# A change to a kernel

A Trainium2 kernel in raw Bass. Each change is traced through the code before it is run; then its result is given, and at the end why.

## The inputs

The reference program's inputs, by name, type and shape:

~~~text
x: float32 [8, 100, 512]
ctx_2048: float32 [8, 361, 512]
itok_BxS_0_1023: int32 [8, 100]
mask_BxS2_ik0: int32 [8, 361]
mask_BxS2_ff1: float32 [8, 361]
L0_xattn_W_kvc: float32 [512, 128]
L0_xattn_W_dq: float32 [512, 192]
L0_xattn_W_uq: float32 [192, 2048]
L0_xattn_W_qr: float32 [192, 1024]
L0_xattn_W_uk: float32 [128, 2048]
L0_xattn_W_kr: float32 [128, 64]
L0_xattn_W_uv: float32 [128, 2048]
L0_xattn_W_o: float32 [2048, 512]
L0_ffn_router_w: float32 [512, 8]
L0_ffn_gate_up_w: float32 [8, 512, 512]
L0_ffn_down_w: float32 [8, 256, 512]
L0_ffn_shared_gate_w: float32 [512, 256]
L0_ffn_shared_up_w: float32 [512, 256]
L0_ffn_shared_down_w: float32 [256, 512]
L1_xattn_Wq: float32 [512, 512]
L1_xattn_bq: float32 [512]
L1_xattn_Wk: float32 [512, 512]
L1_xattn_bk: float32 [512]
L1_xattn_Wv: float32 [512, 512]
L1_xattn_bv: float32 [512]
L1_xattn_Wo: float32 [512, 512]
L1_xattn_bo: float32 [512]
L1_xattn_ln_gamma: float32 [512]
L1_xattn_ln_beta: float32 [512]
L1_xattn_residual_scale: float32 []
L1_ffn_w1: float32 [2048, 512]
L1_ffn_w2: float32 [512, 2048]
L2_xattn_Wq: float32 [512, 512]
L2_xattn_bq: float32 [512]
L2_xattn_Wk: float32 [512, 512]
L2_xattn_bk: float32 [512]
L2_xattn_Wv: float32 [512, 512]
L2_xattn_bv: float32 [512]
L2_xattn_Wo: float32 [512, 512]
L2_xattn_bo: float32 [512]
L2_ffn_w_gate_up: float32 [4096, 512]
L2_ffn_w_down: float32 [512, 2048]
L3_xattn_Wq: float32 [512, 512]
L3_xattn_bq: float32 [512]
L3_xattn_Wk: float32 [512, 512]
L3_xattn_bk: float32 [512]
L3_xattn_Wv: float32 [512, 512]
L3_xattn_bv: float32 [512]
L3_xattn_Wqf: float32 [64, 32]
L3_xattn_Wkf: float32 [64, 32]
L3_xattn_Wo: float32 [512, 512]
L3_xattn_bo: float32 [512]
L3_ffn_topk_idx: int32 [2, 256, 4]
L3_ffn_topk_weight: float32 [2, 256, 4]
L3_ffn_gate_weight: float32 [16, 352, 512]
L3_ffn_up_weight: float32 [16, 352, 512]
L3_ffn_down_weight: float32 [16, 512, 352]
~~~

## The kernel

This version passes the check below. Parts that the changes do not touch are left out, as marked.

~~~python
from contextlib import ExitStack
import concourse.bass as bass
import numpy as np
from concourse import mybir
ALU = mybir.AluOpType
ACT = mybir.ActivationFunctionType
AX = mybir.AxisListType
F32 = mybir.dt.float32
F32R = mybir.dt.float32r
BF16 = mybir.dt.bfloat16
I32 = mybir.dt.int32
P = 128
D = 512
KD = D // P
B, S = 8, 100
T = B * S
HALF = T // 2
# ... lines 18 to 20 left out
class Core:
    SHARED, SET_SIZES = 39, (68, 45)
    def __init__(self, nc, ctx, stages):
        self.nc, self.ctx, self.sems = nc, ctx, {}
        self.holders = [nc.alloc_semaphore(name=f"held_{n}") for n in range(self.SHARED + sum(self.SET_SIZES))]
# ... lines 26 to 29 left out
    def sem(self, name):
        if name not in self.sems:
            owner = name.split("_")[0] if name.split("_")[0] in self.stages else "shared"
            n, size = self.used[owner], self.SHARED
            self.used[owner] += 1
            if owner != "shared":
                parity = self.stages[owner] % 2
                size, at = self.SET_SIZES[parity], self.first_of(parity) + n
            else:
                at = n
            assert n < size, f"too many semaphores for {owner}"
            number = self.holders[at].num
            self.nc.release_semaphore(self.holders[at])
            self.sems[name] = self.holders[at] = self.nc.alloc_semaphore(name=name, num=number)
        return self.sems[name]
# ... lines 45 to 61 left out
def wait(engine, semaphore, value):
    if isinstance(value, int) and value <= 0:
        return
    engine.wait_ge(semaphore, value)
def product(pe, outs, weight_hi, weight_lo, moving, first, last):
    n = len(outs)
    for i in range(n):
        pe.matmul(outs[i], weight_hi, moving[i][0], start=first, stop=False)
        pe.matmul(outs[i], weight_hi, moving[i][1], start=False, stop=False)
    for i in range(n):
        mm = pe.matmul(outs[i], weight_lo, moving[i][0], start=False, stop=last)
    return mm
# ... lines 74 to 77 left out
        self.before, self.groups_before = number * B, number * (B // self.GROUP)
# ... lines 79 to 100 left out
    def deviation(self, act, g):
        c, cut = self.c, slice(g * self.GROUP, (g + 1) * self.GROUP)
        act.wait_ge(c.sem("ln_moments"), self.before + (g + 1) * self.GROUP)
        act.activation(c.ln_std[0:S, cut], c.ln_moments[0:S, cut, 1], ACT.Sqrt, bias=c.eps[0:S, 0:1]).then_inc(
            c.sem("ln_std"), 1)
# ... lines 106 to 112 left out
    def normalise(self, act, b):
        c = self.c
        act.wait_ge(c.sem("ln_shift"), self.groups_before + b // self.GROUP + 1)
        if b >= self.ring and self.last_rows is None:
            act.wait_ge(c.sem("ln_back"), self.backs_before + b - self.ring + 1)
        c.apart(act)
        act.activation(self.row(b), self.bank(b)[0:S, :], ACT.Identity, bias=c.ln_shift[0:S, b:b + 1],
                       scale=c.ln_inverse[0:S, b:b + 1]).then_inc(c.sem("ln_rows"), 1)
    def back(self, pe, b):
        c = self.c
        pe.wait_ge(c.sem("ln_rows"), self.before + b + 1)
        for k in range(KD):
            mm = pe.transpose(self.bank(b)[:, k * S:(k + 1) * S], self.row(b)[:, k * P:(k + 1) * P], c.identity[0:S, 0:S])
        mm.then_inc(c.sem("ln_back"), 1)
    def high(self, act, b):
        c = self.c
        act.wait_ge(c.sem("ln_back"), self.backs_before + b + 1)
        act.activation(c.xn_hi[:, :, b * S:(b + 1) * S], self.bank(b)[:, 0:KD * S].rearrange("p (k s) -> p k s", k=KD),
                       ACT.Copy).then_inc(c.sem("ln_xn_hi"), 1)
    def low(self, dve, b):
        c = self.c
        dve.wait_ge(c.sem("ln_xn_hi"), self.splits_before + b + 1)
        dve.tensor_tensor(c.xn_lo[:, :, b * S:(b + 1) * S], self.bank(b)[:, 0:KD * S].rearrange("p (k s) -> p k s", k=KD),
                          c.xn_hi[:, :, b * S:(b + 1) * S], ALU.subtract).then_inc(c.sem("ln_xn_lo"), 1)
    def wait_low(self, pe, batches):
        pe.wait_ge(self.c.sem("ln_xn_lo"), self.splits_before + batches)
    def root_table(self, act):
        act.wait_ge(self.c.sem("constants"), 2)
        act.activation(self.c.ln_spare[:, 0:1], self.c.eps[:, 0:1], ACT.Sqrt)
def wait_for_input(c, pe, st, batches=B):
    st.norm.wait_low(pe, min(batches, st.norm.batches))
# ... lines 144 to 150 left out
def half_back(n, pe, h):
    for b in half(n, h):
        n.back(pe, b)
# ... lines 154 to 165 left out
def half_act(n, act, h, between=None):
    if not n.split:
        return half_rows(n, act, h)
    pairs = half(n, h)[::2]
    for b in pairs:
        n.deviation(act, b // 2)
        if b > pairs[0]:
            n.high(act, b - 2)
            n.high(act, b - 1)
            if between:
                between()
        n.normalise(act, b)
        n.normalise(act, b + 1)
    n.high(act, pairs[-1])
    n.high(act, pairs[-1] + 1)
# ... lines 181 to 207 left out
    def __init__(self, name, index, chunks, blocks, tokens, scale, slabs_at, experts=0):
# ... lines 209 to 211 left out
        self.slabs_at, self.experts = slabs_at, experts
# ... lines 213 to 471 left out
    first = 1 if st.scale != "none" else 0
# ... lines 473 to 538 left out
class RoutedFfn(Ffn):
    ROUTED, TOP = 8, 2
    INNER, SLAB = 256, 3072
    TILES, ROWS = 20, 3
    ROUND = 1.5 * 2.0 ** 23
    def s(self, name):
        return self.c.sem(f"{self.name}_{name}")
# ... lines 546 to 565 left out
        at = np.cumsum([0, *widths])
# ... lines 567 to 603 left out
        at = self.slabs_at + 6 * e
# ... lines 605 to 608 left out
        at = self.slabs_at + 6 * self.ROUTED
# ... lines 610 to 780 left out
        before = None
# ... lines 782 to 851 left out
        e, step = self.ROUTED, self.s("ranking")
# ... lines 853 to 878 left out
        g, k, e, step = B, self.TOP, self.ROUTED, self.s("ranking")
# ... lines 880 to 935 left out
        e, t, step, done = self.ROUTED, self.TILES, self.s("ranking"), self.s("tables")
# ... lines 937 to 955 left out
    def dve(self, c, dve):
# ... lines 957 to 987 left out
        def sums(h):
            dve.wait_ge(self.s(f"sum_landed{h}"), 32)
            for x in range(2):
                first, second = (self.sum[:, k, 4 * h + 2 * x:4 * h + 2 * x + 2, :] for k in range(2))
# ... lines 992 to 1003 left out
class ChosenFfn:
    NAMES, TILES, PLACES = 4, 31, 32
# ... lines 1006 to 1012 left out
        self.slabs_at, self.experts = slabs_at, experts
        self.groups, self.slabs_each = tokens // P, 3 * blocks
    def s(self, name):
        return self.c.sem(f"{self.name}_{name}")
# ... lines 1017 to 1032 left out
        at = np.cumsum([0, e, P, self.PLACES, g, 1, P])
# ... lines 1034 to 1057 left out
        sp.dma_start(self.constants[:, :], c.a["places"]).then_inc(c.sem("names_landed"), 16)
# ... lines 1059 to 1065 left out
        g, k, e, step = self.groups, self.NAMES, self.experts, c.sem("places")
# ... lines 1067 to 1087 left out
        g, e, step, bank = self.groups, self.experts, c.sem("places"), c.psum[:, 7, :]
# ... lines 1089 to 1101 left out
    def early_places(self, c, dve):
        g, k, e, step = self.groups, self.NAMES, self.experts, c.sem("places")
        flat, tiles = self.products, self.PLACES
# ... lines 1105 to 1152 left out
        dve.wait_ge(step, 29)
# ... lines 1154 to 1161 stand in the diff
        hits, ids = self.tile_values[:, :, 0, :], self.tile_values[:, :, 1, :]
        dve.tensor_tensor(hits, self.own_tile[:, :].unsqueeze(2).broadcast_to([P, n, tiles]),
                          self.tile_ids.unsqueeze(1).broadcast_to([P, n, tiles]), ALU.is_equal).then_inc(step, 1)
        dve.wait_ge(step, 31)
        dve.tensor_tensor(hits, hits, self.counts_once[:, :].unsqueeze(2).broadcast_to([P, n, tiles]), ALU.mult).then_inc(
# ... lines 1167 to 1170 left out
                              ALU.mult).then_inc(c.sem("table_parts"), 1)
# ... lines 1172 to 1177 stand in the diff
        dve.tensor_scalar(self.rows_f[:, :], bank[:, tiles:2 * tiles], 0.5, self.beyond, ALU.is_lt, ALU.mult).then_inc(step, 1)
        dve.wait_ge(step, 33)
        dve.scalar_tensor_tensor(self.rows_f[:, :], bank[:, tiles:2 * tiles], -1.0, self.rows_f[:, :], ALU.add,
# ... lines 1181 to 1184 left out
        dve.tensor_tensor(over, self.ends[:, :].unsqueeze(1).broadcast_to([P, tiles, e]),
                          self.tile_ids.unsqueeze(2).broadcast_to([P, tiles, e]), ALU.is_le).then_inc(step, 1)
# ... lines 1187 to 1193 left out
    def table_pe(self, c, pe):
        n, tiles = self.groups * self.NAMES, self.PLACES
        pe.wait_ge(c.sem("table_parts"), 2 + self.groups)
        for x in range(n):
            mm = pe.matmul(c.psum[:, 5, 0:2 * tiles], self.lane_hits[:, x, :],
                           self.tile_values[:, x, :, :].rearrange("p x t -> p (x t)"), start=x == 0, stop=x == n - 1)
        mm.then_inc(c.sem("table_units"), 1)
# ... lines 1201 to 1203 left out
    def load_gate_up(self, c, sp, t, at):
# ... lines 1205 to 1207 left out
        sp.dma_start(self.gate_up[:, q, 0:wide * 512].rearrange("p (a n) -> p a n", a=wide),
                     c.slabs[bass.DynSlice(at, wide), :, :].rearrange("a p n -> p a n")).then_inc(landed, 16)
        sp.dma_start(self.gate_up[:, q, wide * 512:wide * 512 + left],
                     c.slabs[bass.DynSlice(at + wide, 1), :, 0:left].rearrange("a p n -> p (a n)")).then_inc(landed, 16)
# ... lines 1212 to 1381 left out
class Attention:
# ... lines 1383 to 1390 left out
        self.places = ([self.K_AT + j for j in range(4)] + [self.V_AT + j for j in range(4)]
                       + [self.Q_AT + j for j in range(4)] + [self.Q_AT + j for j in range(4)])
# ... lines 1393 to 1396 left out
        self.w_hi, self.w_lo = (c.sb(own, n + x, [P, 12, 512], F32R) for x in ("_w_hi", "_w_lo"))
        self.out_raw = c.sb(own, n + "_out_raw", [P, 2, 512])
        self.ctx_hi, self.ctx_lo = (c.sb(own, n + x, [P, 2, KD, CP], F32R) for x in ("_ctx_hi", "_ctx_lo"))
# ... lines 1400 to 1403 left out
        self.ctx_raw = c.sb(own, n + "_ctx_raw", [P, KD, CP])
# ... lines 1405 to 1418 left out
    def s(self, name):
        return self.c.sem(f"{self.name}_{name}")
# ... lines 1421 to 1428 left out
    def slab(self, c, sp, i):
        sp.dma_start(self.raw(i), c.slabs[self.slabs_at + i, :, :]).then_inc(self.landed(i)[0], 16)
# ... lines 1431 to 1437 left out
    def sync(self, c, sp):
# ... lines 1439 to 1451 left out
        def body(b, q, more, two_more):
            if two_more:
                sp.wait_ge(self.s("ctx_split"), b + 2)
                sp.dma_start(self.ctx_raw[:, :, :], c.a["ctx"][bass.DynSlice(b + 2, 1), :, :, :].rearrange(
                    "a p k t -> p (a k) t") if not isinstance(b, int) else c.a["ctx"][b + 2, :, :, :]).then_inc(
                        self.s("ctx_landed"), 16)
            self.sync_batch(c, sp, b)
            if isinstance(b, int) and b == 0:
                for i in (14, 15):
                    sp.wait_ge(self.s("w_split"), i - 1)
                    self.slab(c, sp, i)
# ... lines 1463 to 1475 left out
    def pool(self, c, pool):
# ... lines 1477 to 1483 left out
        def body(b, q, more, two_more):
            if two_more:
                self.split_context(pool, b + 2, q)
            if isinstance(b, int) and b == 0:
                for i in range(13, 16):
                    self.split_weight(pool, i)
# ... lines 1490 to 2030 left out
        def low(m, i):
            dve.wait_ge(self.s("o_hi"), i + 1)
            dve.tensor_tensor(c.xn_lo[:, m, tokens_of(b)], self.o[:, m % 2, :], c.xn_hi[:, m, tokens_of(b)],
                              ALU.subtract).then_inc(self.s("o_lo"), 1)
# ... lines 2035 to 2075 left out
        step = self.s("mask_steps")
# ... lines 2077 to 2163 left out
class LinearAttention(Attention):
    EARLY_UNITS = ()
    EPS = 1e-8
    PAIRS = HEADS // 2
# ... lines 2168 to 2188 left out
        at = 1536 + (m % 2 * 2 + x) * 384
# ... lines 2190 to 2330 left out
        i, step, bank = b * 4 + m, self.s("norm_steps"), 4 + m % 2
# ... lines 2332 to 2346 left out
class BitFfn:
# ... lines 2348 to 2355 left out
    def s(self, name):
        return self.c.sem(f"{self.name}_{name}")
# ... lines 2358 to 2424 left out
    def pe(self, c, pe):
# ... lines 2426 to 2437 left out
        def first():
            turn_x_whole(0)
            pe.wait_ge(self.s("w_whole"), KD)
        def body(i, before, now, after):
# ... lines 2442 to 2487 left out
    def act(self, c, act):
# ... lines 2489 to 2494 left out
        def first():
# ... lines 2496 to 2499 left out
        def body(i, before, now, after):
# ... lines 2501 to 2532 left out
    def dve(self, c, dve):
# ... lines 2534 to 2558 left out
        def body(i, before, now, after):
# ... lines 2560 to 2584 left out
        def first():
# ... lines 2586 to 2608 left out
class LatentAttention:
# ... lines 2610 to 2612 left out
    PAIRS = HEADS // 2
    KVC, KR = 3, 4
    RAW = 3
    FIRST = 4
    LAST = FIRST + 3 * PAIRS
    def __init__(self, name, index, slabs_at):
        self.name, self.index, self.slabs_at = name, index, slabs_at
    def s(self, name):
        return self.c.sem(f"{self.name}_{name}")
    def buffers(self, c, own):
        n, self.c = self.name, c
        self.q_rot = c.sb(own, n + "_q_rot", [P, self.PAIRS, T])
        self.q_latent = c.sb(own, n + "_q_latent", [P, self.HEADS - 4, T])
        self.w_hi, self.w_lo = (c.sb(own, n + x, [P, 5, 512], F32R) for x in ("_w_hi", "_w_lo"))
        self.w_raw = c.sb(own, n + "_w_raw", [P, self.RAW, 512])
# ... lines 2628 to 2631 left out
        with ExitStack() as late:
            self.out_w_hi, self.out_w_lo = (c.sb(late, n + x, [P, 2, 2, D], F32R) for x in ("_out_w_hi", "_out_w_lo"))
            self.o_hi, self.o_lo = (c.sb(late, n + x, [P, 2, 2, T], F32R) for x in ("_o_hi", "_o_lo"))
        for st in c.early:
            st.scratch(self.q_latent[:, 8:12, :].rearrange("p m t -> p (m t)"))
        self.ql_hi, self.ql_lo = (c.sb(own, n + x, [P, self.HEADS, S], F32R) for x in ("_ql_hi", "_ql_lo"))
# ... lines 2638 to 2643 stand in the diff
        self.l_turned = c.sb(own, n + "_l_turned", [P, 2, 3, P])
# ... lines 2645 to 2659 left out
    def q_latent_of(self, c, head):
        if isinstance(head, int):
            return c.xn[:, head, :] if head < 4 else self.q_latent[:, head - 4, :]
        return self.q_latent[:, bass.DynSlice(head - 4, 1), :].rearrange("p a t -> p (a t)")
    def steps(self, engine, body):
        body(0, 0, True)
        body(1, 1, True)
        with engine.Fori(1, self.PAIRS // 2 - 1) as i:
            body(i * 2, 0, True)
            body(i * 2 + 1, 1, True)
        body(self.PAIRS - 2, 0, True)
        body(self.PAIRS - 1, 1, False)
    def slab_landed(self, engine, n, j=0):
        engine.wait_ge(self.s(f"w_landed{n % 3}"), (j + n // 3 + 1) * 16)
# ... lines 2674 to 2677 left out
    def sync(self, c, sp):
        def slab(n, j=0):
            if not isinstance(j, int) or n + 3 * j >= 3:
                sp.wait_ge(self.s("w_split"), j * 3 + n - 2)
# ... lines 2682 to 2693 stand in the diff
                    slab(first + x, j)
            return body
        self.steps(sp, step(self.FIRST))
        sp.wait_ge(self.s("ctx_split"), 1)
        sp.dma_start(self.ctx_raw[:, :, :], c.a["ctx"][1, :, :, :]).then_inc(self.s("ctx_landed"), 16)
        def batch(b, q, more, two_more):
            if two_more:
                sp.wait_ge(self.s("ctx_split"), b + 2)
                sp.dma_start(self.ctx_raw[:, :, :], c.a["ctx"][bass.DynSlice(b + 2, 1), :, :, :].rearrange(
                    "a p k t -> p (a k) t") if not isinstance(b, int) else c.a["ctx"][b + 2, :, :, :]).then_inc(
                        self.s("ctx_landed"), 16)
        batches(sp, batch)
        self.steps(sp, step(self.LAST))
# ... lines 2707 to 2730 stand in the diff
        pool.tensor_copy(self.ids_f[:, :], self.ids[:, :]).then_inc(self.s("ids_f"), 1)
# ... lines 2732 to 2736 left out
        def batch(b, q, more, two_more):
            for m in range(4):
# ... lines 2739 to 2741 left out
                    self.low_latent_queries(c, pool, b + 1, m)
# ... lines 2743 to 2749 stand in the diff
            self.s("ctx_split"), 1)
# ... lines 2751 to 2756 left out
    def make_mask(self, c, pool, b, q):
        out, early, step = self.outside[:, q, :], self.early_enough, self.s("mask_steps")
# ... lines 2759 to 2761 left out
        pool.tensor_scalar(early, self.distance[:, :], 0.0, None, ALU.is_le).then_inc(step, 1)
        pool.tensor_scalar(out, self.distance[:, :], -float(self.LOOKBACK), None, ALU.is_ge).then_inc(step, 1)
        pool.wait_ge(step, b * 3 + 2)
        pool.tensor_tensor(out, out, early, ALU.mult).then_inc(step, 1)
# ... lines 2766 to 2768 left out
    def pe(self, c, pe):
        for b in range(B):
# ... lines 2771 to 2796 stand in the diff
                    at = (x * 2 + k) * P
                    uq = slice(k * P, (k + 1) * P)
                    mm = product(pe, [c.psum[:, 4, at:at + P]], self.w_hi[:, x, uq], self.w_lo[:, x, uq],
                                 [(self.w_hi[:, x, uk], self.w_lo[:, x, uk])], True, True)
            mm.then_inc(self.s("fused_units"), 1)
            pe.wait_ge(self.s("w_split"), j * 3 + self.FIRST + 3)
            wait(pe, self.s("rot_read"), j * 2)
            for x in range(2):
                for k in range(2):
                    w = slice((x * 2 + k) * P, (x * 2 + k + 1) * P)
                    mm = product(pe, [c.psum[:, 2 * x + h, 0:HALF] for h in range(2)], self.w_hi[:, 2, w],
# ... lines 2808 to 2814 stand in the diff
                    wait(pe, self.s("ql_copied"), j * 2)
                for k in range(2):
                    w = slice(k * P, (k + 1) * P)
# ... lines 2818 to 2823 stand in the diff
        for m in range(4):
            self.pe_piece(c, pe, 0, 0, m)
# ... lines 2826 to 2838 stand in the diff
            pe.wait_ge(self.s("out_w_lo"), j + 1)
            pe.wait_ge(self.s("o_lo"), j + 1)
# ... lines 2841 to 2852 left out
        def last_unit(h, m):
            j, u = self.PAIRS - 1, h * KD + m
            pe.wait_ge(self.s("added"), j * 4 + max(u - 3, 0))
            for x in range(2):
                w = slice(m * P, (m + 1) * P)
                mm = product(pe, [c.psum[:, u % 4, 0:HALF]], self.out_w_hi[:, j % 2, x, w], self.out_w_lo[:, j % 2, x, w],
# ... lines 2859 to 2867 stand in the diff
            wait(pe, self.s("l_turned"), b * 2)
# ... lines 2869 to 2906 left out
    def pe_batch(self, c, pe, b, q, more):
        turned = self.turned(c)
        for m in range(4):
            i = b * 4 + m
            wait(pe, self.s("turned_01"), i)
            for pair in range(2):
                pe.wait_ge(self.s("normalised"), i * 4 + 2 * pair + 2)
                for t, (a, z) in enumerate(KEY_TILES):
                    if pair == 0 and t == 2:
                        wait(pe, self.s("o_copied"), i)
# ... lines 2917 to 2922 left out
            if m < 3:
# ... lines 2924 to 2929 stand in the diff
                pe.wait_ge(self.s("l_turned"), b * 2 + 2)
            for t, (a, z) in enumerate(KEY_TILES):
                mm = pe.matmul(c.psum[:, 6, 0:4 * S], self.l_turned[0:z - a, q, t, :], turned[0:z - a, t, :],
# ... lines 2933 to 2953 stand in the diff
                self.s("fused_hi"), 1)
            if more:
                for x in range(3):
                    if x == 2:
                        act.wait_ge(self.s("rot_units"), j * 2 + 2)
                    high(x, self.FIRST + 3 + x, j)
            for x in range(2):
                act.wait_ge(self.s("ql_units"), j * 2 + x + 1)
                act.activation(self.q_latent_of(c, j * 2 + x).rearrange("p (h t) -> p h t", h=2),
                               c.psum[:, 4 + 2 * x:6 + 2 * x, 0:HALF], ACT.Copy).then_inc(self.s("ql_copied"), 1)
# ... lines 2964 to 2970 left out
        act.wait_ge(self.s("ql_copied"), self.HEADS)
# ... lines 2972 to 2974 left out
        batches(act, lambda b, q, more, two_more: self.act_batch(c, act, b, q, more, two_more))
# ... lines 2976 to 2983 stand in the diff
            if not isinstance(j, int) or j:
                act.wait_ge(self.s("out_units"), j * 4)
            if more:
                split_output(j + 1, 1 - q)
# ... lines 2988 to 2997 stand in the diff
    def act_context(self, act, b):
        act.wait_ge(self.s("ctx_landed"), (b + 1) * 16)
        act.wait_ge(self.s("piece0"), b)
        act.activation(self.ctx_hi[:, :, :], self.ctx_raw[:, :, :], ACT.Copy).then_inc(self.s("ctx_hi"), 1)
# ... lines 3002 to 3015 left out
    def queries_of(self, c, b, m):
        t, heads, pairs = tokens_of(b), slice(4 * m, 4 * m + 4), slice(2 * m, 2 * m + 2)
        return [(c.xn[:, :, t] if m == 0 else self.q_latent[:, 4 * m - 4:4 * m, t],
                 self.ql_hi[:, heads, :], self.ql_lo[:, heads, :]),
                (self.q_rot[:, pairs, t], self.qr_hi[:, pairs, :], self.qr_lo[:, pairs, :])]
# ... lines 3021 to 3031 stand in the diff
            act.activation(self.probs[:, g, :], self.probs[:, g, :], ACT.Exp, bias=self.lowest[:, g:g + 1],
                           scale=-1.0, accum_out=self.total[:, g:g + 1]).then_inc(self.s("exps"), 1)
    def act_batch(self, c, act, b, q, more, two_more):
        turned = self.turned(c)
        for m in range(4):
# ... lines 3037 to 3040 left out
            if more:
                act.wait_ge(self.s("s_units"), i * 2 + 2)
                self.act_queries(c, act, b + 1, m)
# ... lines 3044 to 3049 stand in the diff
            c.apart(act)
            act.activation(into, c.psum[:, 6, 0:4 * S].rearrange("p (g s) -> p g s", g=4), ACT.Copy).then_inc(
                self.s("o_copied"), 1)
            if two_more and m == 1:
# ... lines 3054 to 3066 stand in the diff
                              self.qc_hi[:, m, :].rearrange("p (h t) -> p h t", h=2), ALU.subtract).then_inc(
# ... lines 3068 to 3070 left out
        def step(j, q, more):
            dve.wait_ge(self.s("fused_hi"), j + 1)
# ... lines 3073 to 3078 stand in the diff
                for h in range(2):
                    dst = self.rotated(c, x)[:, h * HALF:(h + 1) * HALF].rearrange("p (b s) -> p b s", s=S)
                    ins = dve.tensor_tensor(dst, c.psum[:, 2 * x + h, 0:HALF].rearrange("p (b s) -> p b s", s=S),
                                            table[:, :].unsqueeze(1).broadcast_to([P, HALF // S, S]), ALU.mult)
                    if h == 0:
                        ins.then_inc(self.s("rot_first_half"), 1)
                ins.then_inc(self.s("rot_read"), 1)
            dve.wait_ge(self.s("rot_read"), j * 2 + 2)
            dve.wait_ge(self.s("rot_first_half"), j * 2 + 2)
# ... lines 3088 to 3094 stand in the diff
        for m in range(4):
# ... lines 3096 to 3101 left out
        self.dve_mask(c, dve, 0, 0, 0)
# ... lines 3103 to 3118 stand in the diff
            if not more:
# ... lines 3120 to 3127 left out
        def last_added(h, m):
            j, u = self.PAIRS - 1, h * KD + m
            dve.wait_ge(self.s("out_units"), j * 4 + u + 1)
# ... lines 3131 to 3137 stand in the diff
    def dve_piece(self, c, dve, b, q, m):
        bank = c.psum[:, 7, 0:CP]
        if m == 0:
            dve.wait_ge(self.s("l_hi"), b + 1)
            dve.wait_ge(self.s("latent"), b + 1)
            dve.tensor_tensor(self.l_lo[:, q, :], bank, self.l_hi[:, q, :], ALU.subtract).then_inc(self.s("l_lo"), 1)
# ... lines 3144 to 3158 left out
    def low_rotary_keys(self, dve, b, q):
        dve.wait_ge(self.s("kr_hi"), b + 1)
        dve.tensor_tensor(self.kr_lo[:, q, :], self.k_rot[:, 0, :], self.kr_hi[:, q, :], ALU.subtract).then_inc(
            self.s("kr_lo"), 1)
    def low_latent_queries(self, c, engine, b, m):
        i = b * 4 + m
        whole, high, low = self.queries_of(c, b, m)[0]
        engine.wait_ge(self.s("q_hi"), i * 2 + 1)
        c.apart(engine)
        engine.tensor_tensor(low, whole, high, ALU.subtract).then_inc(self.s("q_split"), 1)
    def low_rotary_queries(self, c, dve, b, m):
        i = b * 4 + m
        whole, high, low = self.queries_of(c, b, m)[1]
# ... lines 3172 to 3194 left out
    def dve_batch(self, c, dve, b, q, more):
        turned = self.turned(c)
        for m in range(4):
# ... lines 3198 to 3209 left out
            if m < 3 or more:
# ... lines 3211 to 3216 stand in the diff
    c.norms = []
    for n, st in enumerate(stages):
        before = stages[n - 1] if n else None
# ... lines 3220 to 3237 left out
def program(nc, a, out, stages):
    with ExitStack() as ctx:
        c = Core(nc, ctx, stages)
        c.a = a
        c.slabs, c.out = a["slabs"], out
        c.psum = ctx.enter_context(nc.psum_tensor("psum", [P, 8, 512], F32))
# ... lines 3244 to 3256 left out
        early = [st for st in stages if isinstance(st, ChosenFfn)]
        c.early = early
        for st in early:
            st.early_buffers(c, ctx)
        with ExitStack() as shared:
            c.xn_hi = c.sb(shared, "xn_hi", [P, KD, T], F32R)
            c.xn_lo = c.sb(shared, "xn_lo", [P, KD, T], F32R)
# ... lines 3264 to 3267 left out
        for st in stages:
# ... lines 3269 to 3335 left out
def tiles(w, rows, cols):
    full = np.zeros((rows * P, cols * P), w.dtype)
    full[:w.shape[0], :w.shape[1]] = w
    return full.reshape(rows, P, cols, P).transpose(0, 2, 1, 3)
def slabs(blocks):
    blocks = np.stack(blocks)
    pad = -len(blocks) % 4
    if pad:
        blocks = np.concatenate([blocks, np.zeros((pad, P, P), blocks.dtype)])
    return blocks.reshape(-1, 4, P, P).transpose(0, 2, 1, 3).reshape(-1, P, 512)
# ... lines 3346 to 3353 left out
        out.append(slabs([d[k, m] for m in range(KD) for k in range(nb)]))
# ... lines 3355 to 3362 left out
def l0f_slabs(i):
    experts = [(w[:, :w.shape[1] // 2], w[:, w.shape[1] // 2:], d)
# ... lines 3365 to 3378 left out
def l0f_arrays(i):
# ... lines 3380 to 3384 left out
    places = [every(np.arange(e)), every(np.arange(P)), every(np.arange(t)), (token + 1).reshape(P, -1),
# ... lines 3386 to 3390 left out
def l3f_arrays(i):
# ... lines 3392 to 3396 left out
    places = np.concatenate([every(np.arange(e)), every(lane), every(np.arange(32)), token + 1, (n + 1 + lane)[:, None],
# ... lines 3398 to 3404 left out
def attention_arrays(i, layer, name, more=()):
# ... lines 3406 to 3429 left out
def bit_arrays(i):
    pieces = [w.T.reshape(-1, P, w.shape[0]).transpose(1, 0, 2).reshape(P, KD, -1).transpose(1, 0, 2)
              for w in (i["L1_ffn_w1"], i["L1_ffn_w2"])]
    return {"bit_w": np.ascontiguousarray(np.concatenate(pieces))}
def l0x_slabs(i):
    kvc, dq = i["L0_xattn_W_kvc"], i["L0_xattn_W_dq"]
# ... lines 3436 to 3445 stand in the diff
            up = tiles(head(uq, h).T, 1, 2)[0]
            out.append(slabs([up[0], up[1], head(uk, h).T]))
# ... lines 3448 to 3464 left out
    at, stages = 0, []
# ... lines 3466 to 3495 left out
~~~

## The check

Each version is built for the chip and then run in the instruction-level simulator with its race detector on. The run must end, and the outputs must be finite and agree with the reference within bounds. A version can fail by a data race, a semaphore race, a deadlock, NaN or inf, wrong values, a read of memory that it has not written, or a refusal by the build. The simulator fills memory that was never written with NaN and refuses most reads of bytes that still belong to an earlier tile. The race detector takes semaphore waits and drains, with what follows from them, as order. Queue order serves between TensorE's matmuls and transposes, except in the row-tile case below; on another engine it does not order a compute instruction's write after an earlier compute instruction's read, whatever the distance. It also counts as data races, when nothing orders them, two engines on one PSUM bank and 32-partition quadrant, reads included; two matmuls from different row tiles of one tiling mode into one bank and quadrant; and two Pool instructions in which different Q7 cores both read or both write the same 16 partitions, the cores being counted from each operand's start partition. A wait on an engine's compute instruction covers its earlier compute instructions. Most reads of SBUF or PSUM bytes last written under another tensor's name are refused, padding included.

## Change 1, to the kernel above

~~~diff
--- before.py
+++ after.py
@@ -1154,8 +1154,8 @@
         dve.scalar_tensor_tensor(self.counts_once[:, :], self.repeated[:, :, :].rearrange("p g k -> p (g k)"), 0.5,
                                  self.counts_once[:, :], ALU.is_lt, ALU.mult).then_inc(step, 1)
         dve.wait_ge(step, 30)
-    def early_tables(self, c, dve):
-        g, k, e, step, tiles = self.groups, self.NAMES, self.experts, c.sem("places"), self.PLACES
+    def early_hits(self, c, dve):
+        g, k, step, tiles = self.groups, self.NAMES, c.sem("places"), self.PLACES
         n = g * k
         dve.tensor_tensor(self.lane_hits, self.own_lane[:, :].unsqueeze(2).broadcast_to([P, n, P]),
                           self.lane_ids.unsqueeze(1).broadcast_to([P, n, P]), ALU.is_equal).then_inc(c.sem("table_parts"), 1)
@@ -1172,6 +1172,8 @@
         dve.wait_ge(c.sem("table_parts"), 1 + g)
         dve.tensor_tensor(hits, hits, self.own_weight[:, :].unsqueeze(2).broadcast_to([P, n, tiles]), ALU.mult).then_inc(
             c.sem("table_parts"), 1)
+    def early_tables(self, c, dve):
+        e, step, tiles = self.experts, c.sem("places"), self.PLACES
         dve.wait_ge(c.sem("table_units"), 1)
         bank = c.psum[:, 5, 0:2 * tiles]
         dve.tensor_copy(self.slot_weights[:, :], bank[:, 0:tiles]).then_inc(c.sem("tables"), 1)
@@ -2638,6 +2640,8 @@
         self.qr_hi, self.qr_lo = (c.sb(own, n + x, [P, self.PAIRS, S], F32R) for x in ("_qr_hi", "_qr_lo"))
         self.ctx_raw = c.sb(own, n + "_ctx_raw", [P, KD, CP])
         self.ctx_hi, self.ctx_lo = (c.sb(own, n + x, [P, KD, CP], F32R) for x in ("_ctx_hi", "_ctx_lo"))
+        self.dq_hi, self.dq_lo = (x[:, :, :].rearrange("p k t -> p (k t)")[:, 0:2 * 512].rearrange("p (m n) -> p m n", m=2)
+                                  for x in (self.ctx_hi, self.ctx_lo))
         self.latent = c.sb(own, n + "_latent", [P, CP])
         self.l_hi, self.l_lo, self.kr_hi, self.kr_lo = (
             c.sb(own, n + x, [P, 2, CP], F32R) for x in ("_l_hi", "_l_lo", "_kr_hi", "_kr_lo"))
@@ -2682,12 +2686,13 @@
             src = (c.slabs[self.slabs_at + n + 3 * j, :, :] if isinstance(j, int) else
                    c.slabs[bass.DynSlice(j * 3 + (self.slabs_at + n), 1), :, :].rearrange("a p n -> p (a n)"))
             sp.dma_start(self.w_raw[:, n % 3, :], src).then_inc(self.s(f"w_landed{n % 3}"), 16)
+        for n in range(3):
+            slab(n)
         sp.dma_start(self.ctx_raw[:, :, :], c.a["ctx"][0, :, :, :]).then_inc(self.s("ctx_landed"), 16)
-        for n in range(self.FIRST):
-            slab(n)
         for name, buffer in (("cos_q", self.cos_q), ("sin_q", self.sin_q), ("cos_k", self.cos_k), ("sin_k", self.sin_k),
                              ("ids", self.ids), ("positions", self.positions)):
             sp.dma_start(buffer[:, :], c.a[name]).then_inc(self.s(name + "_landed"), 16)
+        slab(3)
         def step(first):
             def body(j, q, more):
                 for x in range(3):
@@ -2707,24 +2712,34 @@
     def pool(self, c, pool):
         pool.wait_ge(c.sem("residual_ready"), self.index + 1)
         def low(place, n, j=0):
-            pool.wait_ge(self.s("w_hi"), j * 3 + n + 1)
+            pool.wait_ge(self.s("w_hi"), j * 3 + n - 1)
             pool.tensor_tensor(self.w_lo[:, place, :], self.w_raw[:, n % 3, :], self.w_hi[:, place, :],
                                ALU.subtract).then_inc(self.s("w_split"), 1)
-        pool.wait_ge(self.s("ctx_landed"), 16)
-        pool.tensor_copy(self.ctx_hi[:, :, :], self.ctx_raw[:, :, :]).then_inc(self.s("ctx_hi"), 1)
-        self.context_low(pool, 0)
-        for n, place in ((0, self.KVC), (1, self.KR)):
+        for n in range(2):
+            pool.wait_ge(self.s("w_hi"), n + 1)
+            pool.tensor_tensor(self.dq_lo[:, n, :], self.w_raw[:, n, :], self.dq_hi[:, n, :], ALU.subtract).then_inc(
+                self.s("w_split"), 1)
+        for n, place in ((2, self.KVC), (3, self.KR)):
             self.slab_landed(pool, n)
-            pool.tensor_copy(self.w_hi[:, place, :], self.w_raw[:, n % 3, :]).then_inc(self.s("w_hi"), 1)
-            low(place, n)
-        low(0, 2)
-        low(1, 3)
-        def step(first):
-            def body(j, q, more):
-                for x in range(3):
-                    low(x, first + x, j)
-            return body
-        self.steps(pool, step(self.FIRST))
+            pool.tensor_copy(self.w_hi[:, place, :], self.w_raw[:, n % 3, :]).then_inc(self.s("kv_hi"), 1)
+            pool.wait_ge(self.s("kv_hi"), n - 1)
+            pool.tensor_tensor(self.w_lo[:, place, :], self.w_raw[:, n % 3, :], self.w_hi[:, place, :],
+                               ALU.subtract).then_inc(self.s("w_split"), 1)
+        def step(j, q, more):
+            for x in range(3):
+                low(x, self.FIRST + x, j)
+            if isinstance(j, int) and j == 0:
+                pool.wait_ge(self.s("ctx_landed"), 16)
+                pool.wait_ge(self.s("qc_units"), 2)
+                pool.tensor_copy(self.ctx_hi[:, :, :], self.ctx_raw[:, :, :]).then_inc(self.s("ctx_hi"), 1)
+                self.context_low(pool, 0)
+        def last_step(j, q, more):
+            for x in range(3):
+                n, cols = self.LAST + x, slice(0, 512 if x else 2 * P)
+                pool.wait_ge(self.s("w_hi"), j * 3 + n - 1)
+                pool.tensor_tensor(self.last_place(self.w_lo, q, x), self.w_raw[:, n % 3, cols],
+                                   self.last_place(self.w_hi, q, x), ALU.subtract).then_inc(self.s("w_split"), 1)
+        self.steps(pool, step)
         pool.wait_ge(self.s("ql_units"), self.HEADS)
         pool.wait_ge(self.s("ids_landed"), 16)
         pool.wait_ge(self.s("positions_landed"), 16)
@@ -2743,7 +2758,9 @@
                 if m == 1 and two_more:
                     self.context_low(pool, b + 2)
         batches(pool, batch)
-        self.steps(pool, step(self.LAST))
+        self.steps(pool, last_step)
+    def last_place(self, w, q, x):
+        return w[:, x + 2 * q, :] if x else w[:, 0, 2 * P * q:2 * P * (q + 1)]
     def context_low(self, pool, b):
         pool.wait_ge(self.s("ctx_hi"), b + 1)
         pool.tensor_tensor(self.ctx_lo[:, :, :], self.ctx_raw[:, :, :], self.ctx_hi[:, :, :], ALU.subtract).then_inc(
@@ -2771,26 +2788,28 @@
             if b == 7:
                 pe.wait_ge(c.sem("ranks"), 3)
             self.norm.turn(pe, b)
-        for b in range(B):
-            self.norm.back(pe, b)
-        wait_for_input(c, pe, self)
-        pe.wait_ge(self.s("w_split"), self.FIRST)
-        for m in range(2):
+        def query_latent(m, h):
+            pe.wait_ge(self.s("w_split"), m + 1)
+            self.norm.wait_low(pe, 4 * h + 4)
             for k in range(KD):
                 w = slice(k * P, (k + 1) * P)
-                mm = product(pe, [c.psum[:, 2 * m + h, 0:HALF] for h in range(2)], self.w_hi[:, m, w], self.w_lo[:, m, w],
-                             [tuple(x[:, k, h * HALF:(h + 1) * HALF] for x in (c.xn_hi, c.xn_lo)) for h in range(2)],
-                             k == 0, k == KD - 1)
-            mm.then_inc(self.s("qc_units"), 1)
+                mm = product(pe, [c.psum[:, 2 * m + h, 0:HALF]], self.dq_hi[:, m, w], self.dq_lo[:, m, w],
+                             [tuple(x[:, k, h * HALF:(h + 1) * HALF] for x in (c.xn_hi, c.xn_lo))], k == 0, k == KD - 1)
+            if h:
+                mm.then_inc(self.s("qc_units"), 1)
+        half_back(self.norm, pe, 0)
+        for m in range(2):
+            query_latent(m, 0)
+            self.norm.back(pe, 4 + 2 * m)
+            self.norm.back(pe, 5 + 2 * m)
+        for m in range(2):
+            query_latent(m, 1)
         pe.wait_ge(self.s("qc_lo"), 2)
         qc = [[tuple(x[:, k, h * HALF:(h + 1) * HALF] for x in (self.qc_hi, self.qc_lo)) for h in range(2)]
               for k in range(2)]
         def step(j, q, more):
             pe.wait_ge(self.s("w_split"), j * 3 + self.FIRST + 2)
             wait(pe, self.s("ql_copied"), j * 2 - 1)
-            if isinstance(j, int) and j == 1:
-                for st in c.early:
-                    st.table_pe(c, pe)
             for x in range(2):
                 uk = slice(2 * P, 3 * P)
                 for k in range(2):
@@ -2808,7 +2827,7 @@
                                  self.w_lo[:, 2, w], qc[k], k == 0, k == 1)
                 mm.then_inc(self.s("rot_units"), 1)
             pe.wait_ge(self.s("fused_lo"), j + 1)
-            if isinstance(j, int) and j == 1:
+            if not isinstance(j, int) or j > 1:
                 pe.wait_ge(c.sem("tables"), 2)
             for x in range(2):
                 if x:
@@ -2818,6 +2837,10 @@
                     mm = product(pe, [c.psum[:, 4 + 2 * x + h, 0:HALF] for h in range(2)], self.fused_hi[:, x, w],
                                  self.fused_lo[:, x, w], qc[k], k == 0, k == 1)
                 mm.then_inc(self.s("ql_units"), 1)
+            if isinstance(j, int) and j == 1:
+                pe.wait_ge(self.s("ql_copied"), 3)
+                for st in c.early:
+                    st.table_pe(c, pe)
         self.steps(pe, step)
         pe.wait_ge(self.s("ql_copied"), self.HEADS)
         pe.wait_ge(self.s("rot_read"), self.HEADS)
@@ -2826,13 +2849,9 @@
         self.pe_scores(c, pe, 0, 0, 0)
         batches(pe, lambda b, q, more, two_more: self.pe_batch(c, pe, b, q, more))
         def fuse_output(j, q):
-            pe.wait_ge(self.s("w_split"), j * 3 + self.LAST + 3)
-            wait(pe, self.s("out_w_lo"), j)
-            for x in range(2):
-                uv = slice(x * P, (x + 1) * P)
-                mm = product(pe, [c.psum[:, 4 + x, :]], self.w_hi[:, 0, uv], self.w_lo[:, 0, uv],
-                             [(self.w_hi[:, 1 + x, :], self.w_lo[:, 1 + x, :])], True, True)
-            mm.then_inc(self.s("out_w_units"), 1)
+            if not isinstance(j, int) or j > 1:
+                pe.wait_ge(self.s("out_w_lo"), j)
+            self.pe_fuse_output(c, pe, j, q)
         def out(j, q, more):
             if more:
                 fuse_output(j + 1, 1 - q)
@@ -2859,9 +2878,18 @@
                              [tuple(o[:, j % 2, x, h * HALF:(h + 1) * HALF] for o in (self.o_hi, self.o_lo))],
                              x == 0, x == 1)
             mm.then_inc(self.s("out_units"), 1)
-        fuse_output(0, 0)
         pe.wait_ge(self.s("o_copied"), B * 4)
         self.steps(pe, out)
+    def fused_bank(self, j):
+        return 2 if isinstance(j, int) and j == 0 else 4
+    def pe_fuse_output(self, c, pe, j, q):
+        pe.wait_ge(self.s("w_split"), j * 3 + self.LAST + 3)
+        uv_hi, uv_lo = (self.last_place(w, q, 0) for w in (self.w_hi, self.w_lo))
+        for x in range(2):
+            uv = slice(x * P, (x + 1) * P)
+            mm = product(pe, [c.psum[:, self.fused_bank(j) + x, :]], uv_hi[:, uv], uv_lo[:, uv],
+                         [(self.last_place(self.w_hi, q, 1 + x), self.last_place(self.w_lo, q, 1 + x))], True, True)
+        mm.then_inc(self.s("out_w_units"), 1)
     def pe_piece(self, c, pe, b, q, m):
         bank = c.psum[:, 7, 0:CP]
         if m == 0:
@@ -2924,6 +2952,8 @@
                 self.pe_scores(c, pe, b, q, m + 1)
             elif more:
                 self.pe_scores(c, pe, b + 1, 1 - q, 0)
+            else:
+                self.pe_fuse_output(c, pe, 0, 0)
             pe.wait_ge(self.s("turned_01"), i + 1)
             pe.wait_ge(self.s("turned_2"), i + 1)
             if m == 0:
@@ -2933,21 +2963,41 @@
                                start=t == 0, stop=t == 2)
             mm.then_inc(self.s("pv_units"), 1)
     def act(self, c, act):
-        self.norm.root_table(act)
-        for h in range(2):
-            half_act(self.norm, act, h)
         def high(place, n, j=0):
             self.slab_landed(act, n, j)
             act.activation(self.w_hi[:, place, :], self.w_raw[:, n % 3, :], ACT.Copy).then_inc(self.s("w_hi"), 1)
-        act.wait_ge(self.s("w_hi"), 2)
-        high(0, 2)
-        high(1, 3)
+        norm = self.norm
+        norm.root_table(act)
+        norm.deviation(act, 0)
+        for m in range(2):
+            self.slab_landed(act, m)
+            act.activation(self.dq_hi[:, m, :], self.w_raw[:, m, :], ACT.Copy).then_inc(self.s("w_hi"), 1)
+        norm.normalise(act, 0)
+        norm.normalise(act, 1)
+        norm.deviation(act, 1)
+        norm.high(act, 0)
+        norm.high(act, 1)
+        norm.normalise(act, 2)
+        norm.normalise(act, 3)
+        norm.high(act, 2)
+        norm.high(act, 3)
+        norm.deviation(act, 2)
+        high(0, self.FIRST)
+        norm.normalise(act, 4)
+        norm.normalise(act, 5)
+        norm.deviation(act, 3)
+        norm.high(act, 4)
+        norm.high(act, 5)
+        norm.normalise(act, 6)
+        norm.normalise(act, 7)
+        norm.high(act, 6)
+        norm.high(act, 7)
+        for x in range(1, 3):
+            high(x, self.FIRST + x)
         for m in range(2):
             act.wait_ge(self.s("qc_units"), m + 1)
             act.activation(self.qc_hi[:, m, :].rearrange("p (h t) -> p h t", h=2), c.psum[:, 2 * m:2 * m + 2, 0:HALF],
                            ACT.Copy).then_inc(self.s("qc_hi"), 1)
-        for x in range(3):
-            high(x, self.FIRST + x)
         def step(j, q, more):
             act.wait_ge(self.s("fused_units"), j + 1)
             act.activation(self.fused_hi[:, :, :].rearrange("p x n -> p (x n)"), c.psum[:, 4, :], ACT.Copy).then_inc(
@@ -2976,8 +3026,7 @@
         act.wait_ge(self.s("pv_units"), B * 4)
         act.wait_ge(self.s("o_copied"), B * 4)
         def split_output(j, q):
-            act.wait_ge(self.s("out_w_units"), j + 1)
-            act.activation(self.out_w_hi[:, q, :, :], c.psum[:, 4:6, :], ACT.Copy).then_inc(self.s("out_w_hi"), 1)
+            self.high_fused(c, act, j, q)
             for x in range(2):
                 act.activation(self.o_hi[:, q, x, :], self.q_latent_of(c, j * 2 + x), ACT.Copy).then_inc(self.s("o_hi"), 1)
         def out(j, q, more):
@@ -2988,10 +3037,7 @@
                 if isinstance(j, int) and j + 2 >= self.PAIRS:
                     return
                 for x in range(3):
-                    high(x, self.LAST + 6 + x, j)
-        split_output(0, 0)
-        for x in range(3):
-            high(x, self.LAST + 3 + x)
+                    self.high_last(act, j, 2, q, x)
         self.steps(act, out)
         c.norms[self.index + 1].root_table(act)
         half_act(c.norms[self.index + 1], act, 0)
@@ -3021,11 +3067,18 @@
     def act_queries(self, c, act, b, m):
         for whole, high, _ in self.queries_of(c, b, m):
             act.activation(high, whole, ACT.Copy).then_inc(self.s("q_hi"), 1)
-    def high_output(self, act, b, m):
-        if isinstance(b, int) and b == B - 1 and m < 3:
-            n = self.LAST + m
-            self.slab_landed(act, n)
-            act.activation(self.w_hi[:, m, :], self.w_raw[:, n % 3, :], ACT.Copy).then_inc(self.s("w_hi"), 1)
+    def high_output(self, c, act, b, m):
+        if isinstance(b, int) and b == B - 1:
+            for n in ((0, 1, 2), (3,), (4, 5), ())[m]:
+                self.high_last(act, 0, n // 3, n // 3, n % 3)
+    def high_last(self, act, j, ahead, q, x):
+        n, cols = self.LAST + 3 * ahead + x, slice(0, 512 if x else 2 * P)
+        self.slab_landed(act, n, j)
+        act.activation(self.last_place(self.w_hi, q, x), self.w_raw[:, n % 3, cols], ACT.Copy).then_inc(self.s("w_hi"), 1)
+    def high_fused(self, c, act, j, q):
+        at = self.fused_bank(j)
+        act.wait_ge(self.s("out_w_units"), j + 1)
+        act.activation(self.out_w_hi[:, q, :, :], c.psum[:, at:at + 2, :], ACT.Copy).then_inc(self.s("out_w_hi"), 1)
     def act_exps(self, c, act, i):
         for g in range(4):
             act.wait_ge(self.s("masked"), i * 4 + g + 1)
@@ -3044,6 +3097,11 @@
                 self.act_piece(c, act, b + 1, 1 - q, m)
             if m < 3 or more:
                 self.act_exps(c, act, i + 1)
+            else:
+                act.wait_ge(self.s("o_copied"), b * 4 + 1)
+                act.activation(self.o_hi[:, 0, 0, :], self.q_latent_of(c, 0), ACT.Copy).then_inc(self.s("o_hi"), 1)
+                self.high_fused(c, act, 0, 0)
+                act.activation(self.o_hi[:, 0, 1, :], self.q_latent_of(c, 1), ACT.Copy).then_inc(self.s("o_hi"), 1)
             act.wait_ge(self.s("pv_units"), i + 1)
             into = (c.xn if m == 0 else self.q_latent)[:, (0 if m == 0 else m * 4 - 4):(4 if m == 0 else m * 4), tokens_of(b)]
             act.wait_ge(self.s("q_split"), i + 1)
@@ -3054,13 +3112,11 @@
                 self.act_context(act, b + 2)
             if two_more and m == 2:
                 self.act_distance(c, act, b + 2)
-            self.high_output(act, b, m)
+            self.high_output(c, act, b, m)
     def dve(self, c, dve):
         for h in range(2):
             half_dve(self.norm, dve, h)
             half_low(self.norm, dve, h)
-        for st in c.early:
-            st.early_places(c, dve)
         for m in range(2):
             dve.wait_ge(self.s("qc_hi"), m + 1)
             dve.tensor_tensor(self.qc_lo[:, m, :].rearrange("p (h t) -> p h t", h=2), c.psum[:, 2 * m:2 * m + 2, 0:HALF],
@@ -3073,6 +3129,11 @@
             dve.tensor_tensor(self.fused_lo[:, :, :].rearrange("p x n -> p (x n)"), c.psum[:, 4, :],
                               self.fused_hi[:, :, :].rearrange("p x n -> p (x n)"), ALU.subtract).then_inc(
                                   self.s("fused_lo"), 1)
+            for st in c.early:
+                if isinstance(j, int) and j == 0:
+                    st.early_places(c, dve)
+                if isinstance(j, int) and j == 1:
+                    st.early_hits(c, dve)
             for x, table in enumerate((self.cos_q, self.sin_q)):
                 dve.wait_ge(self.s("rot_units"), j * 2 + x + 1)
                 wait(dve, self.s("q_rotated"), j)
@@ -3088,7 +3149,7 @@
             out = self.q_rot[:, j, :] if isinstance(j, int) else self.q_rot[:, bass.DynSlice(j, 1), :].rearrange(
                 "p a t -> p (a t)")
             dve.tensor_tensor(out, self.rotated(c, 0), self.rotated(c, 1), ALU.add).then_inc(self.s("q_rotated"), 1)
-            if isinstance(j, int) and j == 0:
+            if isinstance(j, int) and j == 1:
                 for st in c.early:
                     st.early_tables(c, dve)
         self.steps(dve, step)
@@ -3103,16 +3164,9 @@
         self.dve_normalise(c, dve, 0)
         batches(dve, lambda b, q, more, two_more: self.dve_batch(c, dve, b, q, more))
         def split_output(j, q):
-            dve.wait_ge(self.s("out_w_hi"), j + 1)
-            dve.tensor_tensor(self.out_w_lo[:, q, :, :], c.psum[:, 4:6, :], self.out_w_hi[:, q, :, :],
-                              ALU.subtract).then_inc(self.s("out_w_lo"), 1)
+            self.low_fused(c, dve, j, q)
             for x in range(2):
-                dve.wait_ge(self.s("o_hi"), j * 2 + x + 1)
-                ins = dve.tensor_tensor(self.o_lo[:, q, x, :], self.q_latent_of(c, j * 2 + x), self.o_hi[:, q, x, :],
-                                        ALU.subtract)
-                if x == 0:
-                    ins.then_inc(self.s("o_lo_first"), 1)
-            ins.then_inc(self.s("o_lo"), 1)
+                self.low_output(c, dve, j, q, x)
         def out(j, q, more):
             if more:
                 split_output(j + 1, 1 - q)
@@ -3131,7 +3185,6 @@
             dve.wait_ge(self.s("added"), j * 4)
             into = c.residual[:, m, h * HALF:(h + 1) * HALF]
             dve.tensor_tensor(into, into, c.psum[:, u % 4, 0:HALF], ALU.add).then_inc(self.s("added"), 1)
-        split_output(0, 0)
         self.steps(dve, out)
         dve.wait_ge(self.s("added"), self.PAIRS * 4 + KD)
         dve.nop().then_inc(c.sem("residual_ready"), 1)
@@ -3211,6 +3264,19 @@
                 self.dve_normalise(c, dve, i + 1)
             if more and m == 2:
                 self.low_rotary_keys(dve, b + 1, 1 - q)
+            if not more and m == 3:
+                self.low_output(c, dve, 0, 0, 0)
+                self.low_fused(c, dve, 0, 0)
+                self.low_output(c, dve, 0, 0, 1)
+    def low_fused(self, c, dve, j, q):
+        at = self.fused_bank(j)
+        dve.wait_ge(self.s("out_w_hi"), j + 1)
+        dve.tensor_tensor(self.out_w_lo[:, q, :, :], c.psum[:, at:at + 2, :], self.out_w_hi[:, q, :, :],
+                          ALU.subtract).then_inc(self.s("out_w_lo"), 1)
+    def low_output(self, c, dve, j, q, x):
+        dve.wait_ge(self.s("o_hi"), j * 2 + x + 1)
+        dve.tensor_tensor(self.o_lo[:, q, x, :], self.q_latent_of(c, j * 2 + x), self.o_hi[:, q, x, :],
+                          ALU.subtract).then_inc(self.s("o_lo" if x else "o_lo_first"), 1)
 def make_norms(c, stages):
     number = backs = splits = 0
     ring = c.ln_squares[:, :, :].rearrange("p k t -> p (k t)")[:, 0:6 * D].rearrange("p (r d) -> p r d", r=6)
@@ -3436,10 +3502,10 @@
     uq, qr, uk, kr, uv, o = (i[f"L0_xattn_W_{x}"] for x in ("uq", "qr", "uk", "kr", "uv", "o"))
     heads, rot = LatentAttention.HEADS, LatentAttention.ROT
     exchanged = np.concatenate([np.arange(rot // 2, rot), np.arange(rot // 2)])
-    out = [slabs([t for t in tiles(kvc, KD, 1)[:, 0]]),
-           slabs([np.concatenate([w, w], 1) for w in (kr, kr[:, exchanged])])]
     q_latent = tiles(dq, KD, 2)
-    out += [slabs([q_latent[k, m] for k in range(KD)]) for m in range(2)]
+    out = [slabs([q_latent[k, m] for k in range(KD)]) for m in range(2)]
+    out += [slabs([t for t in tiles(kvc, KD, 1)[:, 0]]),
+            slabs([np.concatenate([w, w], 1) for w in (kr, kr[:, exchanged])])]
     head = lambda w, h: w[:, h * P:(h + 1) * P]
     for j in range(heads // 2):
         for h in (2 * j, 2 * j + 1):
~~~

### Trace

1. Hunks in order.
- `early_tables` splits into `early_hits` (sem `table_parts`) and `early_tables` (PSUM bank 5, `tables`).
- `dq_hi`/`dq_lo` become views of the first 1024 elements of `ctx_hi`/`ctx_lo`.
- sync: slabs 0..2, then context 0, the constants, slab 3.
- pool: new sem `kv_hi`; `w_hi` thresholds drop by 2; context 0 is split after step 0; `last_step` uses `last_place`.
- pe: latent queries by halves; `table_pe` at the end of step 1; `tables` waited for at j>1; first fused output into banks 2,3 inside batch 7.
- act: norm written out, `high_last`, `high_fused`, `o_hi` for pair 0 in batch 7.
- dve: early work spread over steps 0 and 1; `low_fused` and `low_output` in batch 7.
- host: slab order becomes dq, dq, kvc, kr.

2. Early tables. Can `table_pe` overwrite live data in bank 5? Step 1 writes ql x=0 to banks 4,5 and x=1 to 6,7. Act copies x=0 as `ql_copied` 3, and PE waits `pe.wait_ge(self.s("ql_copied"), 3)`. In step 2 the fused product goes to bank 4, and ql x=0 waits for `tables` 2 before touching bank 5. DVE order is `fused_lo` 2, `early_hits`, rotary, `early_tables`; of these PE needs only `fused_lo` 2 and `table_parts` before giving `table_units`. There is no cycle. The scratch lies in `q_latent[:, 8:12]`, heads 12..15, first overwritten at j=6. PE at j=2 needs `fused_lo` 3, which follows `early_tables` on DVE, so that write is ordered. The left-out lines of the split functions could use a dropped local; this cannot be decided from the text.

3. dq views. Slab 0 fills `w_raw[:,0]`. Act writes `dq_hi` 0 and 1 (`w_hi` 1, 2); pool writes `dq_lo` (`w_split` 1, 2). PE waits for `w_split` m+1. Both are written under the ctx tensors' names. The size needs 4*CP >= 1024; three key tiles of at most 128 (`l_turned` has 3) point to CP above 256. Who overwrites them? Pool's context 0 copy waits for `qc_units` 2, given by the last product, so PE's reads, and through them pool's own earlier reads, are done.

4. Slab ring. `slab(n)` waits for `w_split` n-2: slab 3 at 1, slab 4 at 2, slab 5 at 3, slab 6 at 4. Pool splits 0, 1, 2, 3 in that order; kv waits `kv_hi` n-1, which is 1 and 2. Act's `high(0, FIRST)` needs only slab 4, hence pool's dq split, which needs earlier act work. The `w_hi` count for slab 4 is 3, matching n-1. Pool stops after step 0 for `qc_units`; it has already given `w_split` 7, and PE's latent queries need 2, so nothing circles. `kv_hi` adds one semaphore to this stage. The printed names number about 60 against 68; the full count is in left-out lines.

5. Norm and latent queries. Act's printed order repeats `half_act`: deviations 0, 1, 2, 3 with the same highs between. PE backs 0..3, then `query_latent(0,0)` waits for low 4 and writes bank 0, then backs 4,5; `query_latent(1,0)` writes bank 2, then backs 6,7. Banks 0 and 2 held batches 0 and 2, whose lows are among the four waited for. With h=1, low 8 precedes writes to banks 1 and 3. Could normalise 6 starve? It waits for an early back only, given in `half_back`. `qc_units` reaches 1 and 2 only with h=1, so act's reads of banks 0:2 and 2:4 see both halves. Step 0 waits for `qc_lo` 2 before reusing them. This closes.

6. Output weights. LAST is 4+24=28. In batch 7 act lifts 28,29,30 at m=0, 31 at m=1, 32,33 at m=2: `w_hi` 27..32. Pool at j=0, x=0 waits for 27, and at j=1 for 30. Slab 31 needs `w_split` 29, pool's split of slab 28 after its batches. Could pool still be held in batch 7? Its printed query work is for b+1; the exact condition is left out. Landing count for slab 28: residue 1 holds slabs 1,4,..,28, ten of them, and n//3+1 is 10.

7. Places 3 and 4 held KVC and KR. `high_last` with q=1 overwrites them at b=7, m=2. The last piece, for batch 7, is made in batch 6, and batch 7's scores, which act has followed through `masked`, consume its result. Place 0 columns 256:512 are no longer needed. Later, act's out(0) refills q=0 after `out_w_units` 2, so fuse 0 has read them. For out(j), the slab LAST+6+x+3j goes to the same parity q. The orders agree.

8. Banks 2,3 in batch 7, m=3. PE has no explicit wait for score reads at `self.pe_fuse_output(c, pe, 0, 0)`. It did wait for `normalised` i*4+4 before the last transposes; normalising follows the exps, which follow `masked` for all four groups. The score banks are therefore read. The t==2 wait on `o_copied` suggests transposes lie in 4..6, outside 2,3; the exact lines are left out. Act's `high_fused` and DVE's `low_fused` are chained by `out_w_hi`. PE's out(0) waits for `out_w_lo` 1 before adding into banks 0..3. Fuse 1 uses banks 4,5 with no `out_w_lo` wait, but PE has waited for `turned_01` 32. At j=2 the wait for 2 returns.

9. Aliasing of the `late` buffers. They total 16384+25600 = 41984 bytes and the later buffers start at the same place. `o_hi` q=0 covers 16384..22784: the tail of `qr_lo` and part of the context buffers. Is `qr_lo` still read? Act has finished exps of i=31, so all scores are done. `out_w_hi` q=0 lies on `ql_hi`, written after PE's fuse, later in PE order than the scores. `o_lo` q=0 covers 29184..35584: the tail of `ctx_hi` and most of `ctx_lo`, last used for pieces. DVE's write follows `o_hi` 1, which follows DVE's own `masked` 128 on act. `l_turned`, still read by PV, lies beyond: two ql and two qr buffers take 19200 bytes, and with CP > 256 three ctx buffers, `latent` and four two-slot buffers (at least 3*4112+1028+4*2056 = 21588) end at 40788 or more. Its start may thus fall under 41984, but q=0 of `o_lo` ends at 35584, and q=1 comes after `pv_units` 32. This closes.

10. `o_hi` for pair 0 reads `c.xn[:, 0, :]` and `[:, 1, :]`. Heads 0..3 of batch 7 land with `o_copied` b*4+1 = 29, which act waits for. DVE inherits it. The m=3 copy writes `q_latent`, not `xn`. `o_lo` is still incremented once per pair, and PE waits j+1. The symbolic j in the loop gets bank 4 everywhere, since only the int 0 gives 2.

11. Host order. dq tiles are slabs 0,1, kvc 2, kr 3, as pool and act index them. The x=0 last slab holds two tiles, 2*P columns, which `uv_hi[:, uv]` reads in full.

12. Weighing. No fault was found. The riskiest new access is the fuse into banks 2,3 during batch 7, closed by the `normalised` wait before it and by `out_w_lo` 1 after it. What remains is in unseen lines: the semaphore count and locals in the split functions. The forecast is that the version passes.

Verdict before the run: it passes the check (chance of passing: 80 in 100).

### Result

The version passed the check. It also gave the right result on a Trainium2 chip.

## Why change 1 passed

A near version failed with a data race:

~~~text
RaceCondition: Single-core race (core 0)
READ(l0x_qr_lo) without proper synchronization with prior op WRITE(l0x_o_hi) which is Activation instruction #372, but this READ is only synchronized with Activation instructions through #371.
Prior Instruction I-17360 : ACT Activation wait:S[l0x_o_copied]>=29 out=[dt.float32r@l0x_o_hi_set:[[3200, 128], [1, 800]]] in=[dt.float32@xn_set:[[3200, 128], [1, 800]], 0, 1, 0] func=ActivationFunctionType.Copy  update:S[l0x_o_hi]++1
[cut]
~~~

From that version to this one:

~~~diff
--- before.py
+++ after.py
@@ -3070,7 +3070,4 @@
     def high_output(self, c, act, b, m):
         if isinstance(b, int) and b == B - 1:
-            if 0 < m < 3:
-                act.wait_ge(self.s("o_copied"), b * 4 + 1)
-                act.activation(self.o_hi[:, 0, m - 1, :], self.q_latent_of(c, m - 1), ACT.Copy).then_inc(self.s("o_hi"), 1)
             for n in ((0, 1, 2), (3,), (4, 5), ())[m]:
                 self.high_last(act, 0, n // 3, n // 3, n % 3)
@@ -3102,5 +3099,8 @@
                 self.act_exps(c, act, i + 1)
             else:
+                act.wait_ge(self.s("o_copied"), b * 4 + 1)
+                act.activation(self.o_hi[:, 0, 0, :], self.q_latent_of(c, 0), ACT.Copy).then_inc(self.s("o_hi"), 1)
                 self.high_fused(c, act, 0, 0)
+                act.activation(self.o_hi[:, 0, 1, :], self.q_latent_of(c, 1), ACT.Copy).then_inc(self.s("o_hi"), 1)
             act.wait_ge(self.s("pv_units"), i + 1)
             into = (c.xn if m == 0 else self.q_latent)[:, (0 if m == 0 else m * 4 - 4):(4 if m == 0 else m * 4), tokens_of(b)]
@@ -3265,8 +3265,8 @@
             if more and m == 2:
                 self.low_rotary_keys(dve, b + 1, 1 - q)
-            if not more and m >= 2:
-                self.low_output(c, dve, 0, 0, m - 2)
             if not more and m == 3:
+                self.low_output(c, dve, 0, 0, 0)
                 self.low_fused(c, dve, 0, 0)
+                self.low_output(c, dve, 0, 0, 1)
     def low_fused(self, c, dve, j, q):
         at = self.fused_bank(j)
~~~

The easiest place to break was the early `o_hi` write for pair 0. `o_hi` comes from the `late` stack and shares bytes with `qr_lo`, as the message shows by setting a read of the one against a write of the other: the printed sizes put its q=0 half at 16384..22784 and `qr_lo` at 16000..19200, if both sets start together.

Here the write stands in the `else` branch of `act_batch`, reached only at m=3 of batch 7. Act has by then run `act_exps` for i=31, whose `act.wait_ge(self.s("masked"), i * 4 + g + 1)` ends at 128. So the last masking is done, and with it the scores that read `qr_lo`.

The near version wrote from `high_output` at m=1 and m=2, waiting only for `o_copied` 29. That wait covers the source `c.xn`, not the destination. At m=1 act had reached only the exps of i=30, while PE issues the scores of i=31 in its own m=2 trip. The message names `WRITE(l0x_o_hi)` after `S[l0x_o_copied]>=29` and a later `READ(l0x_qr_lo)` ordered only through Activation #371, one short of #372; the reader is likely one of those score matmuls.

The deciding rule, an overwrite waits until all reads of the old bytes are done, comes from the check and the message. The version also gave the right result on the chip.

The trace in hindsight. Step 9 decided it: "Act has finished exps of i=31, so all scores are done" is what the near version lacked. Recounted: 16384+6400 = 22784, ql and qr 19200, `masked` 31*4+3+1 = 128, `o_copied` 29. 

Step 12 ranked the fuse into banks 2,3 as riskiest, but the near failure lay in step 9's overlap. Among the steps resting on left-out lines or a guess: 2 (the locals of the split functions), 3 (CP), 4 ("about 60 against 68"), 5 (the bank of each batch), 6 (pool's condition in batch 7), 8 (where the transposes lie), 9 (the common start and CP).

The pass settles, for the check, the doubts about the semaphore count and the locals of the split functions.

To carry over. When a write into a buffer that reuses another buffer's bytes is moved earlier, check that its waits cover the last reader of the old bytes, and not only the producer of its source.
